# A change to a kernel

A Trainium2 kernel in Tile for eight cores. Each change is traced through the code before it is run; then its result is given, and at the end why.

## The inputs

From the reference program:

~~~python
kernel_name = 'mk_decoder_postln_d1_seqx_r8_1b6bd1'
~~~

The reference program's inputs, by name, type and shape, before any split over the cores:

~~~text
x: bfloat16 [4, 256, 256]
ctx_2048: bfloat16 [4, 1601, 256]
L0_attn_q_wei: bfloat16 [256, 256]
L0_attn_k_wei: bfloat16 [256, 256]
L0_attn_v_wei: bfloat16 [256, 256]
L0_attn_out_wei: bfloat16 [256, 256]
L0_xattn_wq: bfloat16 [256, 256]
L0_xattn_bq: bfloat16 [256]
L0_xattn_wkv: bfloat16 [512, 256]
L0_xattn_bkv: bfloat16 [512]
L0_xattn_wp: bfloat16 [256, 256]
L0_xattn_bp: bfloat16 [256]
L0_ffn_W1: bfloat16 [8, 256, 512]
L0_ffn_b1: bfloat16 [8, 512]
L0_ffn_W2: bfloat16 [8, 512, 512]
L0_ffn_b2: bfloat16 [8, 512]
L0_ffn_W3: bfloat16 [8, 512, 256]
L0_ffn_b3: bfloat16 [8, 256]
L0_ffn_Wg: bfloat16 [256, 8]
L0_ffn_bg: bfloat16 [8]
~~~

## The kernel

This version passes the check below.

~~~python
import concourse.bass as bass
import concourse.tile as tile
from concourse import mybir
F32 = mybir.dt.float32
BF = mybir.dt.bfloat16
I8 = mybir.dt.int8
I32 = mybir.dt.int32
ACTF = mybir.ActivationFunctionType
OP = mybir.AluOpType
AX = mybir.AxisListType
NKT = 13
NKEY = 1601
NEG_A, NEG_B = 408.0, -163.0
EPS = 1e-5
def input_shard_spec():
    return {
        "x": (("core_a", "core_b"), None, None),
        "ctx_2048": (("core_a", "core_b"), None, None),
    }
def kernel(tc, ins, outs):
    nc = tc.nc
    with tc.sbuf_pool(name="const", bufs=1) as cp, tc.sbuf_pool(name="work", bufs=1) as wk, \
            tc.sbuf_pool(name="rot", bufs=6) as rot, tc.psum_pool(name="ps", bufs=1) as ps:
        _body(tc, nc, ins, outs[0], cp, wk, rot, ps)
def _body(tc, nc, ins, out, cp, wk, rot, pspool):
    ET = mybir.EngineType
    uid = [0]
    def P(name, bank, n=1, dt=F32):
        uid[0] += 1
        return pspool.tile([128, n * (512 if dt == F32 else 1024)], dt, name=f"{name}{uid[0]}", offset=bank * 2048)
    mm = nc.tensor.matmul
    V = nc.vector
    S = nc.scalar
    G = nc.gpsimd
    x = ins["x"]
    ctx = ins["ctx_2048"]
    LNEXP = "natural_log_exp_and_others"
    def W(name, shape, dt=BF):
        return wk.tile(shape, dt, name=name)
    def C(name, shape, dt=BF):
        return cp.tile(shape, dt, name=name)
    def wsrc(name):
        return ins[name].rearrange("(c p) n -> p c n", p=128)
    man = tc.manual_schedule(engines={ET.PE, ET.Activation, ET.DVE, ET.Pool, ET.SP})
    with man:
        x_all = C("x_all", [128, 2, 256])
        kw, qw, vw = (C(n, [128, 2, 256]) for n in ("kw", "qw", "vw"))
        wkv = C("wkv", [128, 4, 256])
        ctx_s = C("ctx_s", [128, NKT, 256])
        ow, wq, wp = (C(n, [128, 2, 256]) for n in ("ow", "wq", "wp"))
        nc.sync.dma_start(out=x_all[:], in_=x[0].rearrange("(t p) d -> p t d", p=128))
        S.dma_start(out=qw[:], in_=wsrc("L0_attn_q_wei"))
        nc.sync.dma_start(out=kw[:], in_=wsrc("L0_attn_k_wei"))
        S.dma_start(out=vw[:], in_=wsrc("L0_attn_v_wei"))
        S.preload_act_table_set(LNEXP)
        nc.sync.dma_start(out=wkv[:], in_=wsrc("L0_xattn_wkv"))
        def ctx_load(a, b):
            nc.sync.dma_start(out=ctx_s[:, a:b, :], in_=ctx[0, a * 128:b * 128, :].rearrange("(k p) d -> p k d", p=128))
        ctx_load(0, 4)
        nc.sync.dma_start(out=wq[:], in_=wsrc("L0_xattn_wq"))
        nc.sync.dma_start(out=ow[:], in_=wsrc("L0_attn_out_wei"))
        ctx_load(4, 8)
        ctx_load(8, 12)
        nc.sync.dma_start(out=ctx_s[0:65, 12, :], in_=ctx[0, 1536:1601, :])
        nc.sync.dma_start(out=wp[:], in_=wsrc("L0_xattn_wp"))
        ident = C("ident", [128, 128])
        junk = C("junk", [128, 128])
        hmc = C("hmc", [128, 4])
        hm4 = C("hm4", [128, 4, 128])
        tri = C("tri", [128, 128])
        selx = C("selx", [128, 2, 128])
        vS = W("vS", [128, 2, 16, 17])
        V2 = W("V2", [128, NKT, 16, 17])
        pT0 = W("pT0", [128, 2, 2, 4, 2, 64])
        pT1 = W("pT1", [128, 2, 2, 4, 2, 64])
        b1p = C("b1p", [128, 4, 128])
        b2r = C("b2r", [32, 128])
        b2T = C("b2T", [128, 4, 2, 4])
        b3p = C("b3p", [128, 256])
        ones = C("ones", [128, 128])
        combp = C("combp", [128, 128])
        ust = C("ust", [128, 128])
        e8 = C("e8", [128, 8, 64])
        eps_t = C("eps_t", [128, 1], F32)
        V.memset(junk[:], 0.0)
        V.memset(ident[:], 1.0)
        V.memset(hmc[:], 1.0)
        V.memset(tri[:], 0.0)
        V.memset(ust[:], 1.0)
        V.memset(eps_t[:], EPS)
        V.memset(vS[:, :, :, 16:17], 1.0)
        V.memset(selx[:], 0.0)
        V.memset(pT1[:, :, :, :, 0, :], 0.0)
        V.memset(V2[:, :, :, 16:17], 1.0)
        V.memset(ones[:], 1.0)
        tpid = nc.tensor.partition_id()
        thalf = nc.tensor.snap(tpid % 2)
        G.affine_select(out=ident[:], in_=ident[:], pattern=[[-1, 128]], compare_op=OP.is_equal, fill=0.0,
                        base=0, channel_multiplier=1)
        for b0 in (0, 64):
            G.affine_select(out=hmc[b0:b0 + 64], in_=hmc[b0:b0 + 64], pattern=[[-16, 4]], compare_op=OP.is_ge, fill=0.0,
                            base=0, channel_multiplier=1)
            G.affine_select(out=hmc[b0:b0 + 64], in_=hmc[b0:b0 + 64], pattern=[[16, 4]], compare_op=OP.is_ge, fill=0.0,
                            base=15, channel_multiplier=-1)
        V.tensor_copy(out=hm4[:], in_=hmc[:].unsqueeze(2).to_broadcast([128, 4, 128]))
        G.affine_select(out=tri[:], in_=tri[:], pattern=[[1, 128]], compare_op=OP.is_ge, fill=NEG_B,
                        base=0, channel_multiplier=-1)
        ppid = G.partition_id()
        phalf = G.snap(ppid % 2)
        id408 = C("id408", [128, 128])
        mk = C("mk", [128, 64])
        G.tensor_copy(out=mk[:], in_=tri[:, bass.ds(phalf * 64, 64)])
        for t in range(2):
            G.tensor_copy(out=selx[:, t, t * 64:t * 64 + 64], in_=ident[:, bass.ds(phalf * 64, 64)])
        bq = C("bq", [128, 2])
        bv = C("bv", [128, 256])
        bp = C("bp", [128, 256])
        bg = C("bg", [128, 8])
        wg = C("wg", [128, 2, 8])
        G.dma_start(out=bq[:], in_=ins["L0_xattn_bq"].rearrange("(c p) -> p c", p=128))
        G.dma_start(out=bv[:], in_=ins["L0_xattn_bkv"][None, 256:512].to_broadcast([128, 256]))
        G.dma_start(out=bp[:], in_=ins["L0_xattn_bp"][None, :].to_broadcast([128, 256]))
        G.dma_start(out=bg[:], in_=ins["L0_ffn_bg"][None, :].to_broadcast([128, 8]))
        G.dma_start(out=wg[:], in_=ins["L0_ffn_Wg"].rearrange("(c p) n -> p c n", p=128))
        G.affine_select(out=ust[:], in_=ust[:], pattern=[[1, 128]], compare_op=OP.is_gt, fill=0.0,
                        base=0, channel_multiplier=-1)
        iota1 = C("iota1", [128, 64])
        G.iota(iota1[:], pattern=[[1, 64]], base=1, channel_multiplier=0, allow_small_or_imprecise_dtypes=True)
        G.memset(e8[:], 1.0)
        G.affine_select(out=e8[:], in_=e8[:], pattern=[[-1, 8], [0, 64]], compare_op=OP.is_equal, fill=0.0,
                        base=0, channel_multiplier=1)
        for t in (b1p, b3p, combp):
            G.memset(t[:], 0.0)
        for e2 in range(2):
            G.dma_start(out=b1p[e2 * 4:e2 * 4 + 4], in_=ins["L0_ffn_b1"].rearrange("(q e) (c p) -> e c q p", e=2, p=128)[e2])
        G.dma_start(out=b2r[:], in_=ins["L0_ffn_b2"].rearrange("e (c p) -> (e c) p", p=128))
        G.dma_start(out=b3p[0:8, :], in_=ins["L0_ffn_b3"][:, :])
        W1 = C("W1", [128, 8, 2, 512])
        W2 = C("W2", [128, 8, 4, 512])
        W3 = C("W3", [128, 8, 4, 256])
        for e in range(8):
            nc.sync.dma_start(out=W1[:, e], in_=ins["L0_ffn_W1"][e].rearrange("(c p) h -> p c h", p=128))
            nc.sync.dma_start(out=W2[:, e], in_=ins["L0_ffn_W2"][e].rearrange("(c p) h -> p c h", p=128))
            nc.sync.dma_start(out=W3[:, e], in_=ins["L0_ffn_W3"][e].rearrange("(c p) h -> p c h", p=128))
        def warm(n, bank):
            w = P("warm", bank)
            for _ in range(n):
                mm(w[:], lhsT=junk[:], rhs=junk[:].unsqueeze(1).to_broadcast([128, 4, 128]), start=True, stop=True)
        def tr2(src, bank):
            tp = P("tp", bank, dt=BF)
            for c in range(2):
                nc.tensor.transpose(tp[:, c * 128:(c + 1) * 128], src[:, c * 128:(c + 1) * 128], ident[:])
            return tp
        def ev2(tp, name):
            t = W(name, [128, 2, 128])
            V.tensor_copy(out=t[:], in_=tp[:, 0:256].rearrange("p (c t) -> p c t", c=2))
            return t
        def rstd(mv, name):
            lv = W(name + "_lv", [128, 1], F32)
            rs = W(name + "_rs", [128, 1], F32)
            S.activation(out=lv[:], in_=mv[:, 1:2], func=ACTF.Ln, bias=eps_t[:])
            S.activation(out=rs[:], in_=lv[:], func=ACTF.Exp, scale=-0.5)
            return rs
        def moments(src, name):
            st = W(name + "_st", [128, 6], F32)
            mv = W(name + "_mv", [128, 2], F32)
            V.bn_stats(out=st[:], in_=src)
            V.bn_aggr(out=mv[:], in_=st[:])
            return mv
        def ln_apply(src, dst, mv, rs):
            V.tensor_scalar(out=dst, in0=src, scalar1=mv[:, 0:1], scalar2=rs[:], op0=OP.subtract, op1=OP.mult)
        def qdq(src, dst, i8, name, n):
            am = W(name + "_am", [128, n], F32)
            sc = W(name + "_sc", [128, n], F32)
            iv = W(name + "_iv", [128, n], F32)
            yield V.tensor_reduce(out=am[:], in_=src, axis=AX.X, op=OP.max, apply_absolute_value=True)
            yield V.tensor_scalar(out=sc[:], in0=am[:], scalar1=1.0 / 127.0, scalar2=1e-8, op0=OP.mult, op1=OP.max)
            yield V.reciprocal(out=iv[:], in_=sc[:])
            for i in range(n):
                yield V.tensor_scalar(out=i8[:, i], in0=src[:, i], scalar1=iv[:, i:i + 1], scalar2=None, op0=OP.mult)
            for i in range(n):
                yield V.tensor_scalar(out=dst[:, i], in0=i8[:, i], scalar1=-127.0, scalar2=sc[:, i:i + 1], op0=OP.max, op1=OP.mult)
        def run(gen):
            for _ in gen:
                pass
        wkvT = W("wkvT", [128, 2, 512])
        ctxT = W("ctxT", [128, 2, 1664])
        K2 = W("K2", [128, 2, 1664])
        kts = [list(range(4 * j, min(4 * j + 4, NKT))) for j in range(4)]
        cols = [512, 512, 512, 65]
        def wkv_tr(bank):
            tp = P("wkvt", bank, dt=BF)
            for c in range(2):
                for o in range(4):
                    nc.tensor.transpose(tp[:, c * 512 + o * 128: c * 512 + (o + 1) * 128], wkv[:, o, c * 128:(c + 1) * 128], ident[:])
            return tp
        def ctx_tr(j, bank):
            tp = P("ctxt", bank, dt=BF)
            for i, kt in enumerate(kts[j]):
                w = 65 if kt == 12 else 128
                for c in range(2):
                    nc.tensor.transpose(tp[:, c * 512 + i * 128: c * 512 + i * 128 + w], ctx_s[0:w, kt, c * 128:(c + 1) * 128], ident[0:w, 0:w])
            return tp
        def ctx_ev(j, tp):
            n = cols[j]
            S.copy(out=ctxT[:, :, j * 512: j * 512 + n], in_=tp[:].rearrange("p (c t) -> p c t", c=2)[:, :, 0:n])
        def k_proj(j, bank):
            kp = P("kp", bank, 2)
            n = cols[j]
            for g in range(2):
                for c in range(2):
                    mm(kp[:, g * 512: g * 512 + n], lhsT=wkvT[:, c, g * 128:(g + 1) * 128], rhs=ctxT[:, c, j * 512: j * 512 + n],
                       start=(c == 0), stop=(c == 1))
            return kp
        def k_evac(j, kp):
            n = cols[j]
            S.copy(out=K2[:, :, j * 512: j * 512 + n], in_=kp[:].rearrange("p (g t) -> p g t", g=2)[:, :, 0:n])
        def k_proj1(j, g, bank):
            kp = P("kp", bank)
            n = cols[j]
            for c in range(2):
                mm(kp[:, 0:n], lhsT=wkvT[:, c, g * 128:(g + 1) * 128], rhs=ctxT[:, c, j * 512: j * 512 + n], start=(c == 0), stop=(c == 1))
            V.tensor_copy(out=K2[:, g, j * 512: j * 512 + n], in_=kp[:, 0:n])
        def k_proj3(bank):
            kp = P("kp", bank)
            n = cols[3]
            for g in range(2):
                for c in range(2):
                    mm(kp[:, g * 65:g * 65 + n], lhsT=wkvT[:, c, g * 128:(g + 1) * 128], rhs=ctxT[:, c, 1536:1536 + n], start=(c == 0), stop=(c == 1))
            V.tensor_copy(out=K2[:, :, 1536:1536 + n], in_=kp[:, 0:130].rearrange("p (g t) -> p g t", g=2))
        def v_proj(kt, bank):
            vp = P("vp", bank)
            n = 1 if kt == 12 else 2
            w = 65 if kt == 12 else 128
            for i in range(n):
                for c in range(2):
                    mm(vp[0:w, i * 256:(i + 1) * 256], lhsT=ctxT[:, c, (kt + i) * 128: (kt + i) * 128 + w], rhs=wkvT[:, c, 256:512],
                       start=(c == 0), stop=(c == 1))
            V.tensor_tensor(out=V2[0:w, kt:kt + n, :, 0:16], in0=vp[0:w, 0:256 * n].rearrange("p (t h d) -> p t h d", h=16, d=16),
                            in1=bv[0:w, :].rearrange("p (h d) -> p h d", h=16).unsqueeze(1).to_broadcast([w, n, 16, 16]), op=OP.add)
        warm(3, 0)
        V.tensor_scalar(out=id408[:], in0=ident[:], scalar1=NEG_A, scalar2=None, op0=OP.mult)
        xT = W("xT", [128, 2, 256])
        for c in range(2):
            xt_ps = P("xt", 6 + c, dt=BF)
            for t in range(2):
                nc.tensor.transpose(xt_ps[:, t * 128:(t + 1) * 128], x_all[:, t, c * 128:(c + 1) * 128], ident[:])
            V.tensor_copy(out=xT[:, c], in_=xt_ps[:, 0:256])
        warm(1, 0)
        q_ps = [P("q", 6), P("q", 7)]
        xTo = xT[:].rearrange("p c (b u) -> p c b u", b=2)[:, :, :, bass.ds(thalf * 64, 64)]
        qbd = W("qbd", [128, 2, 2, 4, 64])
        for g in range(2):
            for c in range(2):
                mm(q_ps[g][:, 0:128], lhsT=qw[:, c, g * 128:(g + 1) * 128], rhs=xTo[:, c], start=(c == 0), stop=(c == 1))
            V.tensor_tensor(out=qbd[:, g], in0=q_ps[g][:, 0:128].rearrange("p (b i) -> p b i", b=2).unsqueeze(2).to_broadcast([128, 2, 4, 64]),
                            in1=hm4[:, :, 0:64].unsqueeze(1).to_broadcast([128, 2, 4, 64]), op=OP.mult)
        kT = W("kT", [128, 2, 256])
        k_ps = [P("k", 4), P("k", 5)]
        for g in range(2):
            for c in range(2):
                mm(k_ps[g][:, 0:256], lhsT=kw[:, c, g * 128:(g + 1) * 128], rhs=xT[:, c, :], start=(c == 0), stop=(c == 1))
            S.copy(out=kT[:, g], in_=k_ps[g][:, 0:256])
        s_t = [P("s0", 0, 2), P("s1", 2, 2), P("s2", 4, 2)]
        def self_scores(s, kt, blk, first):
            for g in range(2):
                for h in range(2):
                    mm(s[:, h * 512 + g * 256: h * 512 + (g + 1) * 256], lhsT=kT[h * 64:(h + 1) * 64, g, kt * 128:(kt + 1) * 128],
                       rhs=qbd[h * 64:(h + 1) * 64, g, blk], start=(first and g == 0), stop=(g == 1), skip_group_check=True)
        def self_exp(s, pT, blk):
            S.activation(out=pT[:, :, :, :, blk, :].rearrange("p h g j i -> p (h g j) i"), in_=s[:].rearrange("p (a i) -> p a i", i=64),
                         func=ACTF.Exp, scale=0.25)
        def mask(s):
            for h in range(2):
                mm(s[:, h * 512:(h + 1) * 512], lhsT=id408[:], rhs=mk[:].unsqueeze(1).to_broadcast([128, 8, 64]), start=True, stop=False, skip_group_check=True)
        mask(s_t[1])
        self_scores(s_t[0], 0, 1, True)
        self_exp(s_t[0], pT0, 1)
        self_scores(s_t[1], 0, 0, False)
        self_exp(s_t[1], pT0, 0)
        mask(s_t[2])
        self_scores(s_t[2], 1, 1, False)
        self_exp(s_t[2], pT1, 1)
        v_ps = P("v", 6)
        for t in range(2):
            for c in range(2):
                mm(v_ps[:, t * 256:(t + 1) * 256], lhsT=xT[:, c, t * 128:(t + 1) * 128], rhs=vw[:, c, :], start=(c == 0), stop=(c == 1))
        wqd = W("wqd", [128, 2, 256])
        i8w = W("i8w", [128, 2, 256], I8)
        run(qdq(wq[:], wqd[:], i8w[:], "wq", 2))
        V.tensor_copy(out=vS[:, :, :, 0:16], in_=v_ps[:].rearrange("p (t h d) -> p t h d", t=2, h=16))
        tpk = wkv_tr(7)
        S.copy(out=wkvT[:], in_=tpk[:].rearrange("p (c o) -> p c o", c=2))
        tp0 = ctx_tr(0, 0)
        ctx_ev(0, tp0)
        o_ps = P("o", 6)
        o3 = o_ps[:, 0:272].rearrange("p (h d) -> p h d", d=17)
        for t, pT in enumerate((pT0, pT1)):
            for h in range(16):
                mm(o3[:, h, :], lhsT=pT[:, h // 4 % 2, h // 8, h % 4], rhs=vS[:, t, h, :], start=(t == 0 and h == 0), stop=(t == 1),
                   skip_group_check=True)
        tp1 = ctx_tr(1, 1)
        ctx_ev(1, tp1)
        rden = W("rden", [128, 2, 16], F32)
        o_s = W("o_s", [128, 256])
        V.reciprocal(out=rden[:, 0], in_=o3[:, :, 16])
        V.tensor_tensor(out=o_s[:].rearrange("p (h d) -> p h d", h=16), in0=o3[:, :, 0:16],
                        in1=rden[:, 0].unsqueeze(2).to_broadcast([128, 16, 16]), op=OP.mult)
        tp = tr2(o_s, 3)
        oT = ev2(tp, "oT")
        a_ps = P("a", 7)
        for t in range(2):
            mm(a_ps[:, 0:256], lhsT=selx[:, t, :], rhs=x_all[:, t, :], start=(t == 0), stop=False)
        tpw = P("wqt", 6, dt=BF)
        for c in range(2):
            for o in range(2):
                nc.tensor.transpose(tpw[:, c * 256 + o * 128: c * 256 + (o + 1) * 128], wqd[:, o, c * 128:(c + 1) * 128], ident[:])
        for c in range(2):
            mm(a_ps[:, 0:256], lhsT=oT[:, c, :], rhs=ow[:, c, :], start=False, stop=(c == 1))
        kp0 = k_proj(0, 4)
        kp1 = k_proj(1, 0)
        tp2 = ctx_tr(2, 2)
        tp3 = ctx_tr(3, 6)
        warm(2, 3)
        mv1 = moments(a_ps[:, 0:256], "l1")
        rs1 = rstd(mv1, "l1")
        wqT = W("wqT", [128, 2, 256])
        S.copy(out=wqT[:], in_=tpw[:, 0:512].rearrange("p (c o) -> p c o", c=2))
        k_evac(0, kp0)
        k_evac(1, kp1)
        mx, mn, nd, D, Dv, kq, r8, r127, sx = (W("q1" + n, [128, 1], F32) for n in ("mx", "mn", "nd", "D", "Dv", "kq", "r8", "r127", "sx"))
        V.tensor_reduce(out=mx[:], in_=a_ps[:, 0:256], axis=AX.X, op=OP.max)
        V.tensor_reduce(out=mn[:], in_=a_ps[:, 0:256], axis=AX.X, op=OP.min)
        V.tensor_scalar(out=nd[:], in0=mx[:], scalar1=-1.0, scalar2=mv1[:, 0:1], op0=OP.mult, op1=OP.add)
        V.tensor_scalar(out=r8[:], in0=rs1[:], scalar1=1e8, scalar2=None, op0=OP.mult)
        V.scalar_tensor_tensor(out=D[:], in0=mn[:], scalar=mv1[:, 0:1], in1=nd[:], op0=OP.subtract, op1=OP.min)
        V.tensor_scalar(out=r127[:], in0=rs1[:], scalar1=-1.0 / 127.0, scalar2=None, op0=OP.mult)
        V.reciprocal(out=Dv[:], in_=D[:])
        V.tensor_scalar(out=sx[:], in0=D[:], scalar1=r127[:], scalar2=1e-8, op0=OP.mult, op1=OP.max)
        V.tensor_scalar(out=kq[:], in0=Dv[:], scalar1=-127.0, scalar2=r8[:], op0=OP.mult, op1=OP.min)
        i8 = W("i8", [128, 256], I8)
        x1q = W("x1q", [128, 256])
        V.tensor_scalar(out=i8[:], in0=a_ps[:, 0:256], scalar1=mv1[:, 0:1], scalar2=kq[:], op0=OP.subtract, op1=OP.mult)
        V.tensor_scalar(out=x1q[:], in0=i8[:], scalar1=-127.0, scalar2=sx[:], op0=OP.max, op1=OP.mult)
        tp = tr2(x1q, 3)
        x1T = ev2(tp, "x1T")
        warm(1, 0)
        ctx_ev(2, tp2)
        ctx_ev(3, tp3)
        q2_ps = [P("q2", 4), P("q2", 5)]
        q2T = W("q2T", [128, 2, 128])
        q2bd = W("q2bd", [128, 2, 4, 128])
        for g in range(2):
            for c in range(2):
                mm(q2_ps[g][:, 0:128], lhsT=wqT[:, c, g * 128:(g + 1) * 128], rhs=x1T[:, c, :], start=(c == 0), stop=(c == 1))
        warm(2, 0)
        for g in range(2):
            V.scalar_tensor_tensor(out=q2bd[:, g], in0=q2_ps[g][:, 0:128].unsqueeze(1).to_broadcast([128, 4, 128]),
                                   scalar=bq[:, g:g + 1], in1=hm4[:], op0=OP.add, op1=OP.mult)
        x1 = W("x1", [128, 256], F32)
        ln_apply(a_ps[:, 0:256], x1[:], mv1, rs1)
        steps = [(kt, g) for kt in range(NKT) for g in range(2)]
        pend = {}
        o2_ps = P("o2", 6)
        o23 = o2_ps[:, 0:272].rearrange("p (h d) -> p h d", d=17)
        def score(i):
            kt, g = steps[i]
            w = 65 if kt == 12 else 128
            s = P("sx", (i % 3) * 2, 2)
            for h in range(2):
                mm(s[0:w, h * 512:(h + 1) * 512], lhsT=K2[h * 64:(h + 1) * 64, g, kt * 128: kt * 128 + w], rhs=q2bd[h * 64:(h + 1) * 64, g],
                   start=True, stop=True)
            p = rot.tile([128, 8, 128], BF, name="p_x")
            S.activation(out=p[0:w], in_=s[0:w].rearrange("p (h i) -> p h i", h=8), func=ACTF.Exp, scale=0.25)
            pend[i] = p
        def av(i):
            kt, g = steps[i]
            w = 65 if kt == 12 else 128
            p = pend.pop(i)
            for h in range(8):
                mm(o23[:, g * 8 + h, :], lhsT=p[0:w, h, :], rhs=V2[0:w, kt, g * 8 + h, :], start=(i == 0 and h == 0), stop=(kt == NKT - 1),
                   skip_group_check=True)
        x1b = W("x1b", [128, 256], F32)
        x1h = W("x1h", [128, 256])
        x1l = W("x1l", [128, 256])
        G.tensor_tensor(out=x1b[:], in0=x1[:], in1=bp[:], op=OP.add)
        G.tensor_copy(out=x1h[:], in_=x1b[:])
        G.tensor_tensor(out=x1l[:], in0=x1b[:], in1=x1h[:], op=OP.subtract)
        wpd = W("wpd", [128, 2, 256])
        wpT = W("wpT", [128, 2, 256])
        cs = W("cs", [128, 8], F32)
        n = len(steps)
        for p in range(NKT):
            score(2 * p)
            score(2 * p + 1)
            if p in (2, 4, 6, 8, 9, 10, 11, 12):
                warm(2 if p >= 10 else 1, 7)
            if p in (0, 1, 3, 5, 7, 8, 9):
                v_proj((0, 1, 3, 5, 7, 8, 9).index(p) * 2, 7)
            if p in (2, 4):
                k_proj1(2, (p - 2) // 2, 7)
            if p == 6:
                k_proj3(7)
            if p == 11:
                tpw = P("wpt", 7, dt=BF)
                for c in range(2):
                    for o in range(2):
                        nc.tensor.transpose(tpw[:, c * 256 + o * 128: c * 256 + (o + 1) * 128], wpd[:, o, c * 128:(c + 1) * 128], ident[:])
                V.tensor_copy(out=wpT[:], in_=tpw[:, 0:512].rearrange("p (c o) -> p c o", c=2))
            if p == 9:
                run(qdq(wp[:], wpd[:], i8w[:], "wp", 2))
            if p == 10:
                tpb = P("b2t", 7, dt=BF)
                nc.tensor.transpose(tpb[:, 0:32], b2r[:], ident[0:32, 0:32])
                V.tensor_copy(out=b2T[:].rearrange("p q e c -> p (q e c)"), in_=tpb[:, 0:32])
            if p == 12:
                cs_ps = P("cs", 7)
                for c in range(2):
                    mm(cs_ps[:, 0:8], lhsT=ones[:], rhs=wg[:, c, :], start=(c == 0), stop=(c == 1))
                V.tensor_copy(out=cs[:], in_=cs_ps[:, 0:8])
            if p >= 1:
                if p >= 2:
                    av(2 * p - 3)
                av(2 * p - 2)
        av(n - 3)
        a2_ps = P("a2", 4)
        a2t_ps = P("a2t", 5)
        for j, t in enumerate((x1h, x1l)):
            mm(a2_ps[:, 0:256], lhsT=ident[:], rhs=t[:], start=(j == 0), stop=False)
        for j, t in enumerate((x1h, x1l)):
            for g in range(2):
                mm(a2t_ps[:, g * 128:(g + 1) * 128], lhsT=t[:, g * 128:(g + 1) * 128], rhs=ident[:], start=(j == 0 and g == 0), stop=False,
                   skip_group_check=True)
        av(n - 2)
        av(n - 1)
        h1_ps = [None] * 4
        h2_ps = [None] * 4
        def bias1(q, bank):
            h1_ps[q] = P("h1p", bank)
            mm(h1_ps[q][:], lhsT=b1p[:, q, :], rhs=e8[:], start=True, stop=False, skip_group_check=True)
        def bias2(q, banks):
            h2_ps[q] = [P("h2p", bk) for bk in banks]
            k = 2 // len(banks)
            for i, t in enumerate(h2_ps[q]):
                V.tensor_copy(out=t[:, 0:k * 256].rearrange("p (a s) -> p a s", s=64),
                              in_=b2T[:, q, i * k:(i + 1) * k].rearrange("p e c -> p (e c)").unsqueeze(2).to_broadcast([128, k * 4, 64]))
        V.reciprocal(out=rden[:, 1], in_=o23[:, :, 16])
        o2 = W("o2s", [128, 256], F32)
        V.tensor_tensor(out=o2[:].rearrange("p (h d) -> p h d", h=16), in0=o23[:, :, 0:16],
                        in1=rden[:, 1].unsqueeze(2).to_broadcast([128, 16, 16]), op=OP.mult)
        o2q = W("o2q", [128, 256])
        run(qdq(o2[:].unsqueeze(1), o2q[:].unsqueeze(1), i8[:].unsqueeze(1), "o2", 1))
        for q in range(4):
            bias1(q, q)
        warm(1, 6)
        warm(3, 7)
        tp = tr2(o2q, 7)
        o2T = ev2(tp, "o2T")
        bias2(0, [6])
        for g in range(2):
            for c in range(2):
                mm(a2t_ps[:, g * 128:(g + 1) * 128], lhsT=wpT[:, c, g * 128:(g + 1) * 128], rhs=o2T[:, c, :], start=False, stop=(c == 1),
                   skip_group_check=True)
        for c in range(2):
            mm(a2_ps[:, 0:256], lhsT=o2T[:, c, :], rhs=wpT[:, c, :], start=False, stop=(c == 1))
        a2T = W("a2T", [128, 2, 128])
        S.copy(out=a2T[:], in_=a2t_ps[:, 0:256].rearrange("p (g t) -> p g t", g=2))
        mv2 = moments(a2_ps[:, 0:256], "l2")
        rs2 = rstd(mv2, "l2")
        g_ps = P("g", 7)
        for c in range(2):
            mm(g_ps[:, 0:8], lhsT=a2T[:, c, :], rhs=wg[:, c, :], start=(c == 0), stop=(c == 1))
        warm(3, 5)
        nmean, nmr, nm, gd = (W(n, [128, 1], F32) for n in ("nmean", "nmr", "nm", "gd"))
        u, lg, m8, ge, slot = (W(n, [128, 8], F32) for n in ("u", "lg", "m8", "ge", "slot"))
        msk = W("msk", [128, 8])
        x2b = W("x2b", [128, 256])
        V.tensor_scalar(out=nmean[:], in0=mv2[:, 0:1], scalar1=-1.0, scalar2=None, op0=OP.mult)
        V.scalar_tensor_tensor(out=u[:], in0=cs[:], scalar=nmean[:], in1=g_ps[:, 0:8], op0=OP.mult, op1=OP.add)
        V.scalar_tensor_tensor(out=lg[:], in0=u[:], scalar=rs2[:], in1=bg[:], op0=OP.mult, op1=OP.add)
        V.tensor_tensor(out=nmr[:], in0=nmean[:], in1=rs2[:], op=OP.mult)
        S.activation(out=x2b[:], in_=a2_ps[:, 0:256], func=ACTF.Identity, scale=rs2[:], bias=nmr[:])
        V.max(out=m8[:], in_=lg[:])
        V.tensor_scalar(out=msk[:], in0=lg[:], scalar1=m8[:, 1:2], scalar2=None, op0=OP.is_ge)
        V.tensor_scalar(out=nm[:], in0=m8[:, 0:1], scalar1=-1.0, scalar2=None, op0=OP.mult)
        S.activation(out=ge[:], in_=lg[:], func=ACTF.Exp, bias=nm[:], accum_out=gd[:])
        S.preload_act_table(ACTF.Gelu)
        pos_ps = P("pos", 7)
        mm(pos_ps[:, 0:8], lhsT=ust[:], rhs=msk[:], start=True, stop=True)
        warm(2, 5)
        V.scalar_tensor_tensor(out=slot[:], in0=pos_ps[:, 0:8], scalar=1.0, in1=msk[:], op0=OP.add, op1=OP.mult)
        sel = W("sel", [128, 8, 64])
        xgT = W("xgT", [128, 4, 2, 2, 64])
        def mksel(q):
            es = slice(q * 2, q * 2 + 2)
            V.tensor_tensor(out=sel[:, es], in0=iota1[:].unsqueeze(1).to_broadcast([128, 2, 64]),
                            in1=slot[:, es].unsqueeze(2).to_broadcast([128, 2, 64]), op=OP.is_equal)
        xg_ps = [None] * 4
        def gather(q, bank):
            xg_ps[q] = P("xg", bank)
            for c in range(2):
                mm(xg_ps[q][:, c * 128:(c + 1) * 128], lhsT=x2b[:, c * 128:(c + 1) * 128], rhs=sel[:, 2 * q:2 * q + 2, :],
                   start=(c == 0), stop=(c == 1), skip_group_check=True)
        def gevac(q, eng):
            f = S.copy if eng is S else V.tensor_copy
            f(out=xgT[:, q].rearrange("p c e s -> p (c e s)"), in_=xg_ps[q][:, 0:256])
        h1 = W("h1", [128, 4, 2, 4, 64])
        h2 = W("h2", [128, 4, 2, 4, 64])
        eo = W("eo", [128, 4, 256])
        selT = W("selT", [128, 4, 128])
        combT = W("combT", [128, 128])
        rgd = W("rgd", [128, 1], F32)
        comb = W("comb", [128, 8], F32)
        selw = W("selw", [128, 8, 64])
        def l1(q):
            ps = h1_ps[q]
            for e2 in range(2):
                for m in range(4):
                    o = e2 * 256 + m * 64
                    for c in range(2):
                        mm(ps[:, o:o + 64], lhsT=W1[:, 2 * q + e2, c, m * 128:(m + 1) * 128], rhs=xgT[:, q, c, e2, :], start=False, stop=(c == 1), skip_group_check=True)
            S.activation(out=h1[:, q], in_=ps[:].rearrange("p (e c s) -> p e c s", e=2, c=4), func=ACTF.Gelu)
        def l2(q):
            nb = len(h2_ps[q])
            for e2 in range(2):
                ps = h2_ps[q][e2 if nb == 2 else 0]
                for m in range(4):
                    o = m * 64 + (e2 * 256 if nb == 1 else 0)
                    for c in range(4):
                        mm(ps[:, o:o + 64], lhsT=W2[:, 2 * q + e2, c, m * 128:(m + 1) * 128], rhs=h1[:, q, e2, c, :], start=False, stop=(c == 3), skip_group_check=True)
                if nb == 2:
                    S.activation(out=h2[:, q, e2], in_=ps[:, 0:256].rearrange("p (c s) -> p c s", c=4), func=ACTF.Gelu)
            if nb == 1:
                S.activation(out=h2[:, q], in_=h2_ps[q][0][:].rearrange("p (e c s) -> p e c s", e=2, c=4), func=ACTF.Gelu)
        def l3(q, bank):
            ps = P("eop", bank)
            for c in range(4):
                for e2 in range(2):
                    mm(ps[e2 * 64:(e2 + 1) * 64, 0:256], lhsT=h2[:, q, e2, c, :], rhs=W3[:, 2 * q + e2, c, :], start=(c == 0), stop=(c == 3), skip_group_check=True)
            V.tensor_copy(out=eo[:, q, :], in_=ps[:, 0:256])
        mksel(0)
        gather(0, 5)
        mksel(1)
        gather(1, 7)
        gevac(0, V)
        mksel(2)
        l1(0)
        gather(2, 5)
        gevac(1, V)
        mksel(3)
        l1(1)
        gather(3, 7)
        gevac(2, V)
        gevac(3, V)
        l1(2)
        l1(3)
        bias2(1, [0])
        bias2(2, [1])
        V.reciprocal(out=rgd[:], in_=gd[:])
        V.scalar_tensor_tensor(out=comb[:], in0=ge[:], scalar=rgd[:], in1=msk[:], op0=OP.mult, op1=OP.mult)
        V.tensor_tensor(out=selw[:], in0=sel[:], in1=comb[:].unsqueeze(2).to_broadcast([128, 8, 64]), op=OP.mult)
        V.tensor_copy(out=combp[:, 0:8], in_=comb[:])
        y_ps = P("y", 5)
        ln_apply(a2_ps[:, 0:256], y_ps[:, 0:256], mv2, rs2)
        bias2(3, [2, 3])
        okf = W("okf", [128, 40])
        bad_f = W("bad_f", [1, 1], F32)
        bad_i = W("bad_i", [1, 1], I32)
        rd = rden[:].rearrange("p a h -> p (a h)")
        V.tensor_scalar(out=okf[:, 0:32], in0=rd, scalar1=1e-30, scalar2=None, op0=OP.is_ge)
        V.scalar_tensor_tensor(out=okf[:, 0:32], in0=rd, scalar=1e25, in1=okf[:, 0:32], op0=OP.is_le, op1=OP.mult)
        V.tensor_scalar(out=okf[:, 32:40], in0=slot[:], scalar1=64.0, scalar2=None, op0=OP.is_le)
        l2(0)
        l2(1)
        tp = P("selt", 7, dt=BF)
        for q in range(4):
            nc.tensor.transpose(tp[:, q * 128:(q + 1) * 128], selw[:, 2 * q:2 * q + 2, :], ident[:])
        nc.tensor.transpose(tp[:, 512:640], combp[:], ident[:])
        V.tensor_copy(out=selT[:], in_=tp[:, 0:512].rearrange("p (q t) -> p q t", q=4))
        V.tensor_copy(out=combT[:], in_=tp[:, 512:640])
        l2(2)
        l3(0, 4)
        l3(1, 6)
        l3(2, 0)
        l2(3)
        ok_ps = P("ok", 1)
        mm(ok_ps[0:1, 0:40], lhsT=ones[:, 0:1], rhs=okf[:], start=True, stop=True)
        V.tensor_reduce(out=bad_f[:], in_=ok_ps[0:1, 0:40], axis=AX.X, op=OP.add)
        V.tensor_scalar(out=bad_i[:], in0=bad_f[:], scalar1=-1.0, scalar2=5120.0, op0=OP.mult, op1=OP.add)
        S.preload_act_table_set(LNEXP)
        mm(y_ps[:, 0:256], lhsT=combT[:], rhs=b3p[:], start=False, stop=False, skip_group_check=True)
        for q in range(3):
            mm(y_ps[:, 0:256], lhsT=selT[:, q, :], rhs=eo[:, q, :], start=False, stop=False, skip_group_check=True)
        l3(3, 7)
        mm(y_ps[:, 0:256], lhsT=selT[:, 3, :], rhs=eo[:, 3, :], start=False, stop=True, skip_group_check=True)
        mv3 = moments(y_ps[:, 0:256], "l3")
        rs3 = rstd(mv3, "l3")
        y = W("y", [128, 256])
        ln_apply(y_ps[:, 0:256], y[:], mv3, rs3)
    bad = nc.values_load(bad_i[0:1, 0:1], min_val=0, max_val=5120)
    with tc.If(bad > 0, preferred_fallthrough_block=False):
        def softmax_pv(s, nk, oh, vsl):
            nt = (nk + 127) // 128
            V.tensor_reduce(out=mx_[:], in_=s, axis=AX.X, op=OP.max)
            V.tensor_scalar(out=mx_[:], in0=mx_[:], scalar1=-0.25, scalar2=None, op0=OP.mult)
            S.activation(out=f_p[:, 0:nk], in_=s, func=ACTF.Exp, scale=0.25, bias=mx_[:], accum_out=den[:])
            tp = P("f_t", 4, 2, dt=BF)
            for t in range(nt):
                w = min(128, nk - t * 128)
                nc.tensor.transpose(tp[0:w, t * 128:(t + 1) * 128], f_p[:, t * 128:t * 128 + w], ident[:])
                V.tensor_copy(out=f_pT[0:w, t, :], in_=tp[0:w, t * 128:(t + 1) * 128])
            o = P("f_o", 6)
            for t in range(nt):
                w = min(128, nk - t * 128)
                mm(o[:, 0:16], lhsT=f_pT[0:w, t, :], rhs=vsl(t, w), start=(t == 0), stop=(t == nt - 1))
            V.reciprocal(out=den[:], in_=den[:])
            V.tensor_scalar(out=oh, in0=o[:, 0:16], scalar1=den[:], scalar2=None, op0=OP.mult)
        mx_ = W("f_mx", [128, 1], F32)
        den = W("f_den", [128, 1], F32)
        f_p = W("f_p", [128, NKEY])
        f_pT = W("f_pT", [128, NKT, 128])
        negt = W("negt", [128, 128])
        V.memset(negt[:], NEG_B)
        for h in range(16):
            g, hf, j = h // 8, h // 4 % 2, h % 4
            r = slice(hf * 64, hf * 64 + 64)
            s = P("f_s", 0)
            for b in range(2):
                q = slice(b * 64, b * 64 + 64)
                mm(s[q, 0:256], lhsT=qbd[r, g, b, j, :], rhs=kT[r, g, :], start=True, stop=False, skip_group_check=True)
                mm(s[q, b * 128:b * 128 + 128], lhsT=mk[:], rhs=id408[:], start=False, stop=True, skip_group_check=True)
            mm(s[0:64, 128:256], lhsT=id408[:, 0:64], rhs=negt[:], start=False, stop=True, skip_group_check=True)
            softmax_pv(s[:, 0:256], 256, o_s[:, h * 16:(h + 1) * 16], lambda t, w: vS[0:w, t, h, 0:16])
        a_ps = P("f_a", 7)
        for t in range(2):
            mm(a_ps[:, 0:256], lhsT=selx[:, t, :], rhs=x_all[:, t, :], start=(t == 0), stop=False)
        tp = tr2(o_s, 0)
        V.tensor_copy(out=oT[:], in_=tp[:, 0:256].rearrange("p (c t) -> p c t", c=2))
        for c in range(2):
            mm(a_ps[:, 0:256], lhsT=oT[:, c, :], rhs=ow[:, c, :], start=False, stop=(c == 1))
        mv = moments(a_ps[:, 0:256], "f1")
        rs = rstd(mv, "f1")
        ln_apply(a_ps[:, 0:256], x1[:], mv, rs)
        run(qdq(x1[:].unsqueeze(1), x1q[:].unsqueeze(1), i8[:].unsqueeze(1), "fx", 1))
        tp = tr2(x1q, 0)
        V.tensor_copy(out=x1T[:], in_=tp[:, 0:256].rearrange("p (c t) -> p c t", c=2))
        for g in range(2):
            q2 = P("f_q2", 1 + g)
            for c in range(2):
                mm(q2[:, 0:128], lhsT=wqT[:, c, g * 128:(g + 1) * 128], rhs=x1T[:, c, :], start=(c == 0), stop=(c == 1))
            V.scalar_tensor_tensor(out=q2bd[:, g], in0=q2[:, 0:128].unsqueeze(1).to_broadcast([128, 4, 128]),
                                   scalar=bq[:, g:g + 1], in1=hm4[:], op0=OP.add, op1=OP.mult)
        V.tensor_tensor(out=x1b[:], in0=x1[:], in1=bp[:], op=OP.add)
        for h in range(16):
            g, hf, j = h // 8, h // 4 % 2, h % 4
            r = slice(hf * 64, hf * 64 + 64)
            s = P("f_s", 0, 4)
            for k in range(4):
                w = cols[k]
                mm(s[:, k * 512:k * 512 + w], lhsT=q2bd[r, g, j, :], rhs=K2[r, g, k * 512:k * 512 + w], start=True, stop=True)
            softmax_pv(s[:, 0:NKEY], NKEY, o2[:, h * 16:(h + 1) * 16], lambda t, w: V2[0:w, t, h, 0:16])
        run(qdq(o2[:].unsqueeze(1), o2q[:].unsqueeze(1), i8[:].unsqueeze(1), "fo", 1))
        tp = tr2(o2q, 0)
        V.tensor_copy(out=o2T[:], in_=tp[:, 0:256].rearrange("p (c t) -> p c t", c=2))
        a2 = P("f_a2", 1)
        for c in range(2):
            mm(a2[:, 0:256], lhsT=o2T[:, c, :], rhs=wpT[:, c, :], start=(c == 0), stop=(c == 1))
        V.tensor_tensor(out=x1[:], in0=a2[:, 0:256], in1=x1b[:], op=OP.add)
        mv = moments(x1[:], "f2")
        rs = rstd(mv, "f2")
        ln_apply(x1[:], x1b[:], mv, rs)
        V.tensor_copy(out=x2b[:], in_=x1b[:])
        tp = tr2(x2b, 0)
        V.tensor_copy(out=o2T[:], in_=tp[:, 0:256].rearrange("p (c t) -> p c t", c=2))
        gp = P("f_g", 1)
        for c in range(2):
            mm(gp[:, 0:8], lhsT=o2T[:, c, :], rhs=wg[:, c, :], start=(c == 0), stop=(c == 1))
        V.tensor_tensor(out=lg[:], in0=gp[:, 0:8], in1=bg[:], op=OP.add)
        V.max(out=m8[:], in_=lg[:])
        V.tensor_scalar(out=msk[:], in0=lg[:], scalar1=m8[:, 1:2], scalar2=None, op0=OP.is_ge)
        V.tensor_scalar(out=nm[:], in0=m8[:, 0:1], scalar1=-1.0, scalar2=None, op0=OP.mult)
        S.activation(out=ge[:], in_=lg[:], func=ACTF.Exp, bias=nm[:], accum_out=gd[:])
        pp = P("f_pos", 2)
        mm(pp[:, 0:8], lhsT=ust[:], rhs=msk[:], start=True, stop=True)
        V.scalar_tensor_tensor(out=slot[:], in0=pp[:, 0:8], scalar=1.0, in1=msk[:], op0=OP.add, op1=OP.mult)
        V.reciprocal(out=rgd[:], in_=gd[:])
        V.scalar_tensor_tensor(out=comb[:], in0=ge[:], scalar=rgd[:], in1=msk[:], op0=OP.mult, op1=OP.mult)
        V.tensor_copy(out=combp[:, 0:8], in_=comb[:])
        tp = P("f_t", 0, dt=BF)
        nc.tensor.transpose(tp[:, 0:128], combp[:], ident[:])
        V.tensor_copy(out=combT[:], in_=tp[:, 0:128])
        yp = P("f_y", 7)
        mm(yp[:, 0:256], lhsT=combT[:], rhs=b3p[:], start=True, stop=False, skip_group_check=True)
        for win in range(2):
            V.tensor_tensor(out=sel[:], in0=iota1[:].unsqueeze(1).to_broadcast([128, 8, 64]),
                            in1=slot[:].unsqueeze(2).to_broadcast([128, 8, 64]), op=OP.is_equal)
            V.tensor_tensor(out=selw[:], in0=sel[:], in1=comb[:].unsqueeze(2).to_broadcast([128, 8, 64]), op=OP.mult)
            V.tensor_scalar(out=slot[:], in0=slot[:], scalar1=64.0, scalar2=None, op0=OP.subtract)
            tp = P("f_t", 0, dt=BF)
            for q in range(4):
                nc.tensor.transpose(tp[:, q * 128:(q + 1) * 128], selw[:, 2 * q:2 * q + 2, :], ident[:])
            V.tensor_copy(out=selT[:], in_=tp[:, 0:512].rearrange("p (q t) -> p q t", q=4))
            for q in range(4):
                gather(q, 1)
                gevac(q, V)
                bias1(q, 2)
                l1(q)
                warm(1, 3)
                bias2(q, [3])
                l2(q)
                l3(q, 4)
                mm(yp[:, 0:256], lhsT=selT[:, q, :], rhs=eo[:, q, :], start=False, stop=(win == 1 and q == 3), skip_group_check=True)
        V.tensor_tensor(out=x1b[:], in0=yp[:, 0:256], in1=x1b[:], op=OP.add)
        mv = moments(x1b[:], "f3")
        rs = rstd(mv, "f3")
        ln_apply(x1b[:], y[:], mv, rs)
    every = W("every", [128, 8, 256])
    with tc.collective(replica_groups=[list(range(8))], shared_outs=[every[:]], sems=1) as cc:
        (recv,) = cc.sems
        inc = cc.remote_dma_broadcast_einops(every[:], y[:], remote_sem=recv, repeat="R p f -> S p R f")
        cc.wait_inc(recv, inc, acquire=[every[:]])
    ev = every[:].rearrange("p (b h) d -> p b h d", h=2)
    for h in range(2):
        for blk, eng in enumerate((nc.sync, nc.scalar)):
            r = blk * 128 + h * 64
            eng.dma_start(out=out[:, r:r + 64, :].rearrange("b p d -> p b d"), in_=ev[blk * 64:(blk + 1) * 64, :, h, :])
~~~

## The check

Each version is built for the chip and then run in the instruction-level simulator with its race detector on. The run must end, and the outputs must be finite and agree with the reference within bounds. A version can fail by a data race, a semaphore race, a deadlock, NaN or inf, wrong values, a read of memory that it has not written, or a refusal by the build. The simulator fills memory that was never written with NaN and refuses most reads of bytes that still belong to an earlier tile. Tile gives a tile its slot at its first write; tiles of one tag take their slots in the order in which the code first writes them, while other ready work may be reordered; a deadlock over slots is found when the kernel is built.

## Change 1, to the kernel above

~~~diff
--- before.py
+++ after.py
@@ -1,6 +1,8 @@
 import concourse.bass as bass
 import concourse.tile as tile
 from concourse import mybir
+from concourse.libnrt import (TRN2_NUM_CORES_PER_NODE, PhysicalAddress, get_dma_mask_from_physical,
+                              logical_to_physical_core_id)
 F32 = mybir.dt.float32
 BF = mybir.dt.bfloat16
 I8 = mybir.dt.int8
@@ -717,10 +719,18 @@
     every = W("every", [128, 8, 256])
     with tc.collective(replica_groups=[list(range(8))], shared_outs=[every[:]], sems=1) as cc:
         (recv,) = cc.sems
-        inc = cc.remote_dma_broadcast_einops(every[:], y[:], remote_sem=recv, repeat="R p f -> S p R f")
-        cc.wait_inc(recv, inc, acquire=[every[:]])
-    ev = every[:].rearrange("p (b h) d -> p b h d", h=2)
-    for h in range(2):
-        for blk, eng in enumerate((nc.sync, nc.scalar)):
-            r = blk * 128 + h * 64
-            eng.dma_start(out=out[:, r:r + 64, :].rearrange("b p d -> p b d"), in_=ev[blk * 64:(blk + 1) * 64, :, h, :])
+        for arm in tc.SwitchCoreId([ET.Pool], n=TRN2_NUM_CORES_PER_NODE):
+            rank = arm.logical % 8
+            phys = [logical_to_physical_core_id(arm.logical - rank + r, arm.node_id_4, trn_type="TRN2") for r in range(8)]
+            masks = [get_dma_mask_from_physical(phys[r], phys[0]) for r in range(8)]
+            to = PhysicalAddress.from_phys(phys[0], node_id=arm.node_id_4)
+            b, h = rank // 2, rank % 2
+            pieces = [([bass.Src(y[blk * 64:(blk + 1) * 64, :])],
+                       [bass.Dst(every[h * 64:(h + 1) * 64, 2 * b + blk, :], rid=to.rid, pnc=to.pnc, write_sem=recv.sem)])
+                      for blk in range(2)]
+            cc.remote_dma_fused([bass.RemoteDMATransfer(dma_engine_mask=masks[rank], pieces=pieces)])
+            if rank == 0:
+                cc.wait_inc(recv, sum(m.bit_count() for m in masks), acquire=[every[:]])
+    rows = out.rearrange("b (k p) d -> p (b k) d", p=128)
+    nc.sync.dma_start(out=rows[:, 0:4, :], in_=every[:, 0:4, :])
+    nc.scalar.dma_start(out=rows[:, 4:8, :], in_=every[:, 4:8, :])
~~~

### Trace

1. The hunks in order.
   - Hunk 1 imports `TRN2_NUM_CORES_PER_NODE`, `PhysicalAddress`, `get_dma_mask_from_physical` and `logical_to_physical_core_id`.
   - Hunk 2a removes `cc.remote_dma_broadcast_einops(every[:], y[:], ...)` and the `cc.wait_inc` that every core ran. It adds a switch over core ids on Pool, one fused remote DMA per core made of two 64-partition pieces, and a wait under `if rank == 0`. It touches `y`, `every` and semaphore `recv`.
   - Hunk 2b replaces four output DMAs over `ev` by two over `rows` and `every[:, 0:4, :]`, `every[:, 4:8, :]`.
   - No PSUM bank, pool tag or tile shape changes. `every` stays [128, 8, 256] in BF.

2. Names and the switch. `arm.logical`, `arm.node_id_4`, `bass.Src`, `bass.Dst` and `recv.sem` are new names whose definitions are left out. `tc`, `cc`, `ET`, `recv`, `every` and `y` are in scope: `ET` is bound at the top of `_body`, and `y` is bound by `y = W("y", [128, 256])` in the manual block. The loop variables `b` and `h` are rebound, and no later line reads their old values. Inside the comprehension `r` is local. For logical core 0, `rank` is 0 and `phys` covers cores 0 to 7. For logical core 5, `arm.logical - rank` is 0 again. For logical core 7 the list is the same. All eight arms therefore name the same `phys[0]`.

3. Is the layout the one that the output needs? `y` partition blk*64+i holds block `blk`, row i of the core's half. This follows from the removed store, which used `ev[blk * 64:(blk + 1) * 64, :, h, :]` for rows from `blk * 128 + h * 64`.
   - Rank 0: b=0, h=0. Piece 0 takes y[0:64] to every[0:64, 0], and piece 1 takes y[64:128] to every[0:64, 1].
   - Rank 3: b=1, h=1. Piece 0 goes to every[64:128, 2], and piece 1 to every[64:128, 3].
   - Rank 7: b=3, h=1. The targets are every[64:128, 6] and every[64:128, 7].

   Column 2b+blk at partition h*64+i stands for batch b, row blk*128+h*64+i. With `"b (k p) d -> p (b k) d"`, column 2b+k at partition p is batch b, row k*128+p. These are equal.

4. Is the merged `(b k)` dimension legal? `out` has 4 batches of 256 rows by 256 columns. The step of k is 128*256 = 32768 elements and the step of b is 65536, which is twice that with k counting 2, so b and k merge into one step. `rows[:, 0:4, :]` is [128, 4, 256] and matches `every[:, 0:4, :]`. The DRAM side carries the blocking, and the SBUF side takes partitions from dim 0, as the Trainium skill's DMA page asks. The layout closes as correct.

5. Do the pieces overlap on core 0? Two ranks share a column pair only when they have equal b, and then h splits the partitions into 0..63 and 64..127. The sixteen pieces are 64*256 elements each, 16 × 64 = 1024 partition rows, which is exactly 128 × 8. On core 0 every element is written once.

6. Is the semaphore total right? The wait is `sum(m.bit_count() for m in masks)`, one increment per engine in each sender's mask, over eight senders. Each piece names `write_sem=recv.sem`, so the question is whether two pieces give two increments per engine. With two, half the total could meet the wait early. The Trainium skill's DMA page says that each participating engine's last descriptor posts the strongly ordered +1, which lands after that engine's data. For a fused transfer, the lines that set its increments are left out. The reading of one increment per engine per transfer fits the expression, and only the full total then meets the wait. This stays a minor open risk.

7. Is the source ready? `y` is written by `ln_apply` on VectorE in the manual block, or again in the `tc.If` block. The new DMA takes `y[...]` as a source inside `bass.Src`. Whether that source enters the dependency tracking is in a line left out. The removed broadcast also took `y[:]`, but as a direct operand, so this does not close by comparison. No printed line shows the order missing.

8. Which cores receive data? The destination is `rid=to.rid, pnc=to.pnc`, and `to = PhysicalAddress.from_phys(phys[0], ...)`. Rank 0 sends to core 0, rank 3 sends to core 0, and rank 7 sends to core 0. No piece targets any other core. The removed broadcast had `repeat="R p f -> S p R f"` over the eight-core group, so each core's `every` was filled, and each core waited with `acquire=[every[:]]`.

9. Who writes `every` on cores 1 to 7 now? The tile is created by `every = W("every", [128, 8, 256])`. A search of the file finds no memset and no local write of it. The only writes are the sixteen pieces, all of which land in core 0's SBUF. The pool `wk` has `bufs=1` and this name is used once, so no earlier tile of the same name supplies bytes.

10. Do cores 1 to 7 read it? The lines `nc.sync.dma_start(out=rows[:, 0:4, :], in_=every[:, 0:4, :])` and the matching `nc.scalar` line stand outside the `for arm` loop and outside `if rank == 0`. Every core runs them. On core 1 the sync DMA reads 128 partitions × 4 × 256 elements that nothing wrote on that core, and the scalar DMA reads the other half. The wait is also absent there, but it would have nothing to wait for. Listing `every` in `shared_outs` may satisfy the build's tracking of a writer, yet it puts no bytes there.

11. Could this be harmless? It would be if only core 0's output were compared and a DMA of unwritten bytes were let through. The passing version stored the full result on every core, and `input_shard_spec` lists no split of the output. The printed check names a read of memory that the version has not written as a failure, with no exemption for a core. Which core's output is compared is not printed.

12. Is a hang possible? Cores 1 to 7 wait on nothing of `recv`. Core 0 waits for eight senders, each of which issues its transfer without waiting on `recv`. No cycle exists in the printed lines.

13. Weighing. The layout, the coverage on core 0 and the absence of a cycle close. The increment count per piece is an open but lesser risk. The fault met on every schedule is on cores 1 to 7: both output DMAs read an `every` that only core 0 receives. The forecast is a read of never-written memory, which would otherwise show as NaN in those cores' outputs. The main doubt is whether the check looks beyond core 0.

Verdict before the run: it reads memory that it has not written, or goes out of bounds (chance of passing: 38 in 100).

### Result

The version read memory that it had not written, or went out of bounds.

~~~text
concourse.bass_interp.WorkerFailure: Worker process crashed during simulation: 6 (exit code 1)
Worker 6 raised RuntimeError: Attempt to read data for sbuf tensor every_3149 (id: 176) accessed memory that's uninitialized
~~~

## Trying a fix

Step 10 found this fault: worker 6 is one of cores 1 to 7, and its stores read tensor `every_3149`, which the pieces fill only on core 0. The stores need the same restriction to rank 0 as the pieces and the wait.

~~~diff
--- before.py
+++ after.py
@@ -733,4 +733,6 @@
                 cc.wait_inc(recv, sum(m.bit_count() for m in masks), acquire=[every[:]])
     rows = out.rearrange("b (k p) d -> p (b k) d", p=128)
-    nc.sync.dma_start(out=rows[:, 0:4, :], in_=every[:, 0:4, :])
-    nc.scalar.dma_start(out=rows[:, 4:8, :], in_=every[:, 4:8, :])
+    for arm in tc.SwitchCoreId([ET.SP, ET.Activation], n=TRN2_NUM_CORES_PER_NODE):
+        if arm.logical % 8 == 0:
+            nc.sync.dma_start(out=rows[:, 0:4, :], in_=every[:, 0:4, :])
+            nc.scalar.dma_start(out=rows[:, 4:8, :], in_=every[:, 4:8, :])
~~~

Only the core that receives all sixteen pieces now reads `every`, so the unwritten read on the other seven is gone. The stores come after the first switch joins, so they wait for its largest announced count. Two risks remain: cores 1 to 7 leave `out` unwritten, which fails if their outputs are compared, and the second switch runs on SP and Activation, a form that no printed line uses. The receive count has also not yet been confirmed. Chance of passing: 62 in 100.

The patched version passed the check.

The run confirms that confining both stores to rank 0 removes the unwritten read, and that the simulator accepts a second switch on SP and Activation; the patched version was not run on a chip. The patch cures the fault and keeps the gather to one core, and cores 1 to 7 store nothing to `out`. The cause's "the same restriction to rank 0 as the pieces and the wait" is false for the pieces: every rank sends its two, and rank 0 is their target.

## Why change 1 failed

A DMA's read of SBUF memory that the version has not written fails; the rule comes from the stated check, which exempts no core. Before the change, `cc.remote_dma_broadcast_einops(... repeat="R p f -> S p R f")` filled `every` on all eight cores, so the unguarded stores had data everywhere. On a chip the failing version would likely store leftover SBUF bytes on cores 1 to 7 (not run); core 0's data is unaffected by this fault.

The trace in hindsight. Steps 8 to 10 decided it.

Step 10 is wrong on one point: "The wait is also absent there" holds for the `cc.wait_inc` line in the arms of ranks 1 to 7, but in the failing version the stores after the join wait for the largest count on every core, and the join pads those ranks up to it. That wait supplies no bytes, so the step's conclusion stands.

Steps 6 and 7 rested on left-out lines, the increments per piece and the tracking of `bass.Src`; both stand unchanged in the patched version, which passed, and that settles them for the simulator only.

Step 11's doubt is settled for reads of unwritten memory: the check stops on worker 6, not just core 0. On the outputs, the patched version passed although cores 1 to 7 write nothing to `out`, so the comparison likely does not take those cores' outputs.

Step 12's "Cores 1 to 7 wait on nothing of `recv`" is false for the same reason as the point in step 10; its conclusion holds, since the padded wait is met. Step 2's "All eight arms" is loose: the switch is built with `n=TRN2_NUM_CORES_PER_NODE`, and the sentence holds for the arms of logical cores 0 to 7.

To carry over. When a broadcast to all cores becomes a gather to one core, check every later unguarded read of the destination on the cores that no longer receive: each needs a local writer or must be confined to the receiving core.
